# A change to a kernel

A Trainium2 kernel in raw Bass. Each change is traced through the code before it is run; then its result is given, and at the end why.

## The inputs

From the reference program:

~~~python
kernel_name = 'mk_hybrid_d2_jaxref_r8_c460b9'
~~~

The reference program's inputs, by name, type and shape:

~~~text
L0_attn_a_x: float32 [1, 2048, 256]
L0_attn_a_Wq: float32 [256, 256]
L0_attn_a_Wk: float32 [256, 256]
L0_attn_a_Wv: float32 [256, 256]
L0_attn_a_Wo: float32 [256, 256]
L0_attn_b_Wq: float32 [256, 256]
L0_attn_b_Wk: float32 [256, 256]
L0_attn_b_Wv: float32 [256, 256]
L0_attn_b_Wo: float32 [256, 256]
L0_ffn_w_gate: float32 [1024, 256]
L0_ffn_w_up: float32 [1024, 256]
L0_ffn_w_down: float32 [256, 1024]
L1_attn_a_W_attn: float32 [256, 768]
L1_attn_a_W_proj: float32 [256, 256]
L1_attn_a_lambda_q1: float32 [256]
L1_attn_a_lambda_k1: float32 [256]
L1_attn_a_lambda_q2: float32 [256]
L1_attn_a_lambda_k2: float32 [256]
L1_attn_b_Wkv: float32 [256, 64]
L1_attn_b_Wkup: float32 [64, 256]
L1_attn_b_Wvup: float32 [64, 256]
L1_attn_b_Wq: float32 [256, 256]
L1_attn_b_Wqr: float32 [256, 64]
L1_attn_b_Wkr: float32 [64, 64]
L1_attn_b_Wo: float32 [256, 256]
L1_ffn_weight: float32 [256, 256]
L1_ffn_scale: float32 [256]
~~~

## The kernel

This version passes the check below. Parts that the changes do not touch are left out, as marked.

~~~python
from contextlib import ExitStack
import numpy as np
import concourse.bass as bass
from concourse import mybir
F32 = mybir.dt.float32
F32R = mybir.dt.float32r
BF16 = mybir.dt.bfloat16
I32 = mybir.dt.int32
ALU = mybir.AluOpType
ACT = mybir.ActivationFunctionType
AX = mybir.AxisListType
P = 128
T, D, HID = 2048, 256, 1024
H, DH = 16, 16
NB = T // P
CH = 512
NC = T // CH
BPC = CH // P
KD = D // P
HG = 4
NG = H // HG
NP = HG // 2
VW = DH + 1
HALF = 64
SROWS = 3 * DH
KROWS = SROWS + 2
ROPE = 64
LATENT = 64
LN_EPS = 1e-5
EPS = 1e-7
LOWEST = -3.0e38
LAMBDA_INIT = 0.2
DIFF_SCALE = (D // H // 2) ** -0.5
MAX_NORM = 0.99
LAG = 2
SETS = 3
PAIRS = 2
SLOTS = 3
AR_RING = 5
STACK_STEP = 5
SLACK = 9.0
class Count:
    def __init__(self, base=0):
        self.base, self.k = base, 0
    def next(self):
        self.k += 1
        return self.base + self.k
class Layer:
    def __init__(self, name, causal, zeros, rope, sem):
        self.name, self.causal, self.zeros, self.rope = name, causal, zeros, rope
        self.units, self.chunk_first, self.chunk_last = [], [], []
# ... lines 52 to 58 left out
        self.n_group = self.n_unit // NG
        self.jobs = []
        for g in range(NG):
            for tb in range(NB):
                end = (tb + 1) * P if causal else T
                for i, s0 in enumerate(range(0, end, CH)):
                    w = min(CH, end - s0)
                    self.jobs += [(g, p, tb, i, s0, w, causal and s0 + w == end) for p in range(NP)]
        self.tiles = [(tb, i, s0, w) for g, p, tb, i, s0, w, _ in self.jobs if p == 0 and g == 0] if rope else []
        self.masked = [u for u in range(self.n_unit) if self.diagonal(u)]
        self.mask_no = {u: NP * n for n, u in enumerate(self.masked)}
        self.plan()
        s = lambda x: sem(f"{name}_{x}")
        self.stack_in = s("stack_in")
        self.ones_in = s("ones_in")
        self.max_rows_in = s("max_rows_in")
        self.rope_in = s("rope_in")
# ... lines 76 to 89 left out
    def diagonal(self, u):
        _, c, sb, off = self.units[u]
        return self.causal and sb >= BPC * c
    def plan(self):
        width = lambda u: (CH - self.units[u][3]) / CH
        ones, done_at = [], []
        for n, (g, p, tb, i, s0, w, diag) in enumerate(self.jobs):
            ones.append(((1.24 if self.rope else 1.14) * w / CH + (0.34 if self.rope else 0.1), ("max", n)))
            if n + 1 == len(self.jobs) or self.jobs[n + 1][2] // BPC != tb // BPC:
                cell = g * NC + tb // BPC
# ... lines 100 to 104 left out
        def two(cost, *step):
            nonlocal run
            twos.append((cost, step))
            run += cost
        for u in range(self.n_unit + LAG):
            if u in self.chunk_first:
                starts.append(run)
            if u < self.n_unit:
                for p in range(NP):
                    two((0.9 if self.rope else 0.3) * width(u) + 0.1, "score", u, p)
            if u >= LAG:
                two(1.05 * width(u - LAG) + 0.2, "pv", u - LAG)
# ... lines 117 to 119 left out
        for pt in points:
            while len(hull) > 1 and (hull[-1][1] - hull[-2][1]) * (pt[0] - hull[-2][0]) <= (pt[1] - hull[-2][1]) * (hull[-1][0] - hull[-2][0]):
                hull.pop()
            hull.append(pt)
        def target(x):
            for (x0, y0), (x1, y1) in zip(hull, hull[1:]):
                if x <= x1:
                    return y0 + (y1 - y0) * (x - x0) / (x1 - x0)
            return total
        steps, late, run, given, at = [], [], 0.0, 0.0, 0
        for cost, step in twos:
            while at < len(ones) and given < target(run + cost / 2):
                given += ones[at][0]
                steps.append(ones[at][1])
                at += 1
            if step[0] == "score" and step[1] in self.chunk_first and step[2] == 0:
                cell = self.chunk_first.index(step[1])
                while ("mtr", cell) in [x for _, x in ones[at:at + 200]]:
                    given += ones[at][0]
                    steps.append(ones[at][1])
                    at += 1
                if self.zeros:
                    if cell == 0:
                        steps.append(("rest",))
                    steps.append(("shift", cell))
            if late and late[0][0] <= run:
                steps.append(late.pop(0)[1])
            steps.append(step)
            run += cost
            if step[0] == "pv" and step[1] in self.chunk_last:
                assert not late
                cell = self.chunk_last.index(step[1])
                steps.append(("save", cell))
# ... lines 153 to 155 left out
TAKES = {"max": 2, "mtr": 1, "otr": 1}
def build(nc, a, out):
    nc.disable_value_cache = True
    ctx = ExitStack()
    with ctx:
        def sb(name, shape, dt=F32):
            return ctx.enter_context(nc.sbuf_tensor(name, shape, dt))
        def sem(name):
            return ctx.enter_context(nc.semaphore(name))
        def sb_at(name, shape, dt, offset):
            return nc.alloc_sbuf_tensor_at(name, shape, dt, offset=offset)
        def next_offset():
            return (nc.sbuf_base + 31) // 32 * 32
        X = sb("X", [P, NB, D])
        HT = sb("HT", [P, NC, KD, CH])
        ON = HT[:].rearrange("p c k t -> p (c k t)").rearrange("p (b d) -> p b d", d=D)
        VO = sb("VO", [P, NB * H * VW + 2 * DH - VW])
        VALL = VO[:, 0:NB * H * VW].rearrange("p (b h d) -> p b h d", h=H, d=VW)
        VALUES = VALL[:, :, :, 0:DH]
        v_tile = lambda b, h: VO[:, (b * H + h) * VW:(b * H + h) * VW + 2 * DH]
        q_at = next_offset()
        QR = sb("QR", [P, 2 * NP * T], F32R)
        QF = sb_at("QF", [P, 2 * NP * T], F32, q_at)
        k_at = next_offset()
        KR = sb("KR", [P, 2 * NP * T], F32R)
        KF = sb_at("KF", [P, 2 * NP * T], F32, k_at)
        PF = sb("PF", [P, SETS * HG * CH])
        PT = PF[:].rearrange("p (u j t) -> p u j t", u=SETS, j=HG)
        wa_at = next_offset()
        WA = sb("WA", [P, 6144])
        RQ = sb_at("RQ", [P, 2, T], F32R, wa_at)
        wb_at = next_offset()
        WB = sb("WB", [P, 4096])
        RK = sb_at("RK", [P, 2, T], F32R, wb_at)
        WC = sb("WC", [P, 3072])
        MASK = sb("MASK", [P, CH], BF16)
        JUNK = sb("JUNK", [P, BPC * D], BF16)
        OS = sb("OS", [P, CH])
        IDF = sb("IDF", [P, P])
        IDP = sb("IDP", [P, 2, P], BF16)
        MKP = sb("MKP", [P, 2, P], BF16)
        ONE = sb("ONE", [P, 1])
        CNT = sb("CNT", [P, NB])
        CNTI = sb("CNTI", [P, NB], I32)
        ZLAST = sb("ZLAST", [P, 1])
        MP = sb("MP", [P, NC + 1, NC, 2 * NP * BPC])
        MX = sb("MX", [P, NC, 2 * NP * BPC])
        MRH = sb("MRH", [2 * NP * BPC, P], F32R)
        MRL = sb("MRL", [2 * NP * BPC, P], F32R)
        EM = sb("EM", [P, 2, BPC, HG])
        TV = sb("TV", [P, 2, BPC, HG, DH])
        TZ = sb("TZ", [P, 2, BPC, HG])
        RZ = sb("RZ", [P, BPC, HG])
        ST = sb("ST", [P, BPC, 6])
        MV = sb("MV", [P, BPC, 2])
        NW = sb("NW", [P, 8, BPC])
        LAM = sb("LAM", [P, 8])
        QSC = sb("QSC", [P, 1])
        SEL = sb("SEL", [P, 2])
        PS = ctx.enter_context(nc.psum_tensor("PS", [P, 8 * CH], F32))
        bank = lambda b, n=CH, o=0: PS[:, b * CH + o:b * CH + o + n]
        GT = QF[:, 0:4096].rearrange("p (m t) -> p m t", t=CH)
        LNH = QF[:, 4096:6144].rearrange("p (x b d) -> p x b d", x=2, d=D)
        OT = QF[:, 6144:8192].rearrange("p (x k t) -> p x k t", x=2, k=KD)
        TH = PF[:, 0:1024].rearrange("p (x t) -> p x t", x=2)
        TA = PF[:, 1024:2048].rearrange("p (x t) -> p x t", x=2)
        Y2 = PF[:, 2048:3072].rearrange("p (b d) -> p b d", d=D)
        CUM = PF[:, 2048:4096].rearrange("p (x k t) -> p x k t", x=2, k=KD)
        CKV = PF[0:LATENT, 3072:4096].rearrange("p (x t) -> p x t", x=2)
        VH = PF[:, 4096:5120].rearrange("p (k t) -> p k t", k=KD)
        VS = PF[:, 5120:6144].rearrange("p (x t) -> p x t", x=2)
        STG = PF[:, 4096:6144].rearrange("p (x i t) -> p x i t", x=2, i=2)
        FS = PF[:, 0:(NB - 1) * D].rearrange("p (b d) -> p b d", d=D)
        TRI = PF[:, (NB - 1) * D:(NB - 1) * D + P]
        ONES = PF[:, (NB - 1) * D + P:NB * D]
        VREST = [WC[:, BPC * D * c:BPC * D * (c + 1)].rearrange("p (b d) -> p b d", d=D) for c in range(NC - 1)]
        VREST.append(WB[:, 0:BPC * D].rearrange("p (b d) -> p b d", d=D))
        COS = KF[0:ROPE, 4096:4096 + T]
        SIN = KF[0:ROPE, 4096 + T:4096 + 2 * T]
        RA = WA[0:ROPE, 5120:6144].rearrange("p (x t) -> p x t", x=2)
        WGT = WA[:, 0:2048].rearrange("p (k m) -> p k m", k=KD)
        WUT = WA[:, 2048:4096].rearrange("p (k m) -> p k m", k=KD)
        WDT = WA[:, 4096:6144].rearrange("p (m d) -> p m d", d=D)
        sq = lambda w, o: w[:, o:o + KD * D].rearrange("p (k n) -> p k n", k=KD)
        W0 = {x: sq(WB, 512 * i) for i, x in enumerate(("q", "k", "v", "o"))}
        WL = {x: sq(WB, 2048 + 512 * i) for i, x in enumerate(("q", "k", "v", "o"))}
        WAT = WB[:, 0:1536].rearrange("p (k n) -> p k n", k=KD)
        W1A = {"q": sq(WB, 1536), "k": sq(WB, 2048), "v": WAT[:, :, 2 * D:3 * D], "o": sq(WA, 4096)}
        W2 = {"q": sq(WC, 0), "o": sq(WC, 512)}
        WN = sq(WC, 1024)
        SCALE = WC[:, 1536:1792]
        WKV = WC[:, 1792:1920].rearrange("p (k n) -> p k n", k=KD)
        WQR = [WC[:, 1920 + 128 * i:2048 + 128 * i].rearrange("p (k n) -> p k n", k=KD) for i in range(2)]
        WKR = [WC[0:LATENT, 2176 + 64 * i:2240 + 64 * i] for i in range(2)]
        WKUP = WC[0:LATENT, 2304:2560]
        WVUP = WC[0:LATENT, 2560:2816]
        AR = [WA[:, 4096 + CH * n:4096 + CH * (n + 1)] for n in range(4)] + [WC[:, 1792:2304]]
        ARS = [HT[:, c].rearrange("p k t -> p (k t)") for c in range(NC)]
        NAT = {"gate": QF[:, 0:2048].rearrange("p (m d) -> p m d", d=D),
               "up": QF[:, 2048:4096].rearrange("p (m d) -> p m d", d=D),
               "down": QF[:, 6144:8192].rearrange("p (r m) -> p r m", r=KD)}
        NATL = {x: PF[:, 2048 + 512 * i:2048 + 512 * (i + 1)].rearrange("p (e d) -> p e d", e=KD) for i, x in enumerate(("q", "k", "v", "o"))}
        LV = WC[:, 2048:3072].rearrange("p (i d) -> p i d", d=D)
# ... lines 259 to 261 left out
        scr = {(L.name, w): nc.dram_tensor(f"parts_{L.name}_{w}", (2, D, T), F32, kind="Internal").ap()
               for L in (L0, L1, L2) for w in "qk"}
        scr_ar = nc.dram_tensor("rope_scores", (NB, P, T), F32, kind="Internal").ap()
        scr_r = {w: nc.dram_tensor(f"rope_parts_{w}", (2, ROPE, T), F32, kind="Internal").ap() for w in "qk"}
# ... lines 266 to 268 left out
        w0_in = sem("w0_in")
        w1_in = sem("w1_in")
        w2_in = sem("w2_in")
        lam_in = sem("lam_in")
        rope_tab_in = sem("rope_tab_in")
        const_ready = sem("const_ready")
        gp = sem("gp")
        d_ready, d_free = sem("d_ready"), sem("d_free")
        a_ready, a_free = sem("a_ready"), sem("a_free")
        tanh_ready = sem("tanh_ready")
        v_used = sem("v_used")
        norm_ready = sem("norm_ready")
        high_ready = sem("high_ready")
        rope_ready = sem("rope_ready")
        rope_split = sem("rope_split")
        fs_ready = sem("fs_ready")
        zero_last = sem("zero_last")
        wo1_in = sem("wo1_in")
        parts_out = [sem("parts_out0"), sem("parts_out1")]
        n2_ready, n2_tanh = sem("n2_ready"), sem("n2_tanh")
        lam_dots, lam_exp, lam_done = sem("lam_dots"), sem("lam_exp"), sem("lam_done")
        perm_done = sem("perm_done")
        l1w_free = sem("l1w_free")
        out_dma = sem("out_dma")
        vc = sem("vc")
        x_done = sem("x_done")
        ar_out = [sem(f"ar_out{i}") for i in range(NC)]
        ar_in = [sem(f"ar_in{i}") for i in range(AR_RING)]
        att = {"A": L0, "B": L1, "C": L2}
        def each(*kinds):
            return [(k, c) for k in kinds for c in range(NC)]
        def wave(*kinds):
            return [(kinds[i], c) for t in range(2 * len(kinds) + NC) for i in range(len(kinds)) for c in [t - 2 * i] if 0 <= c < NC]
        start = wave("in", "p0")
        start.insert(start.index(("p0", 0)) + 1, ("wt", 0))
        start.append(("rest", 0))
        PROGRAM = [("in", start), ("A", None), ("", wave("o0", "ffn", "lin", "ffn") + each("p1")), ("B", None),
                   ("", wave("o1", "hyp", "p2") + each("ar")), ("C", None), ("", wave("o2", "hypout"))]
        HAS_NORM = {"in", "o0", "ffn", "lin", "o1", "hyp", "o2"}
        OUTW = {"o0": W0["o"], "o1": W1A["o"], "o2": W2["o"], "lin": WL["o"]}
        PROJ = {"p0": (L0, W0, T ** -0.5), "p1": (L1, W1A, None), "p2": (L2, W2, (DH + ROPE) ** -0.5)}
        N_TRANSPOSED = 16
        BANKS = {"in": (0, 0), "wt": (0, N_TRANSPOSED), "rest": (0, NB // 2), "p0": (4, 2), "p1": (4, 2), "p2": (8, 3), "o0": (2, 2), "o1": (2, 2), "o2": (2, 2),
                 "ffn": (18, 0), "lin": (6, 2), "hyp": (2, 0), "hypout": (2, 0)}
        ar_banks = lambda c: (BPC * (c + 1), 0)
        D_COUNT, A_COUNT, HT_AT = {}, {}, []
        NORM_OF = {}
        d_total, a_total = 0, 0
        for kind, steps in PROGRAM:
            if steps is None:
                D_COUNT[kind], A_COUNT[kind] = d_total, a_total
                continue
            pending = False
            for i, (k, c) in enumerate(steps):
                steps[i] = (k, c, d_total, a_total)
                d_banks, a_banks = ar_banks(c) if k == "ar" else BANKS[k]
                d_total += d_banks
                a_total += a_banks
                if k == "wt":
                    wt_done = a_total
                if k == "rest":
                    rest_a0 = steps[i][3]
                if pending:
                    a_total += KD
                    HT_AT.append(a_total)
                pending = k in HAS_NORM
                if pending:
                    NORM_OF[k, c] = len(HT_AT)
        ar_place, ar_use = [], []
        for n, (tb, _, _, _) in enumerate(L2.tiles):
            ar_place.append(n % NC)
            ar_use.append(ar_place.count(ar_place[n]))
        L_KEY = {"a": "A", "b": "B", "c": "C"}
        block = ctx.enter_context(nc.Block())
        STACK_DMAS = 16 * 12
        ROW_DMAS = 16 * 8
        ROPE_DMAS = 16 * 8
        PARTS_ORDER = [("q", 0), ("q", 1), ("k", 0), ("k", 1)]
        N_CONST = 9
        ROPE_PARTS = ((0, 0), (0, 1), (1, 0))
        passed = {n: sem(f"passed_{n}") for n in ("sp", "pool", "dve")}
        def settled(name, engine):
            engine.sem_inc(passed[name], 1)
        @block.sync
        def _(sp):
# ... lines 354 to 364 left out
            for i, x in enumerate(("lq1", "lk1", "lq2", "lk2")):
                sp.dma_start(LV[:, i, :], a[x].partition_broadcast(P)).then_inc(lam_in, 16)
            sp.dma_start(SEL[:], a["rows"]).then_inc(lam_in, 16)
            parts, rope_parts = Count(), Count()
            parts_at = {}
            def project(kind, c, d0):
                L = PROJ[kind][0]
                t = slice(c * CH, (c + 1) * CH)
                tiles = [(scr[L.name, w][:, e * P:(e + 1) * P, t], P) for w, e in PARTS_ORDER]
                if L.rope:
                    tiles += [(scr_r[w][:, :, t], ROPE) for w in "qk"]
                for i, (dst, rows) in enumerate(tiles):
                    if i == 0 and c > 0:
                        parts_in_dram(L, c - 1)
                    n = parts.next() - 1
                    if rows == P:
                        sp.wait_ge(d_free, d0 + i + 1)
                    else:
                        sp.wait_ge(rope_split, rope_parts.next())
                    sp.dma_start(dst.rearrange("i f t -> f i t"), STG[0:rows, n % 2, :, :]).then_inc(parts_out[n % 2], 16)
                    if (kind, c, i) == ("p0", 1, 0):
                        sp.wait_ge(a_free, wt_done)
                        sp.wait_ge(const_ready, N_CONST)
                    if c > 0:
                        load_chunk(L, c - 1, range(3 * i // len(tiles), 3 * (i + 1) // len(tiles)))
                        if L.rope and i < 4:
                            load_rope(L, c - 1, range(i, i + 1))
                parts_at[L.name, c] = parts.k
            def load_stacks(L, group, parity, t=slice(0, T), pieces=range(3)):
                for n in pieces:
                    for dst, w, i in ((QR, "q", (0, 0, 1)[n]), (KR, "k", (0, 1, 0)[n])):
                        x = scr[L.name, w][i, bass.ds(group * (HG * DH), HG * DH), t].rearrange("(q h d) t -> h d q t", q=NP, h=2)
                        for h in range(2):
                            rows = slice(HALF * h + n * DH, HALF * h + (n + 1) * DH)
                            y = dst[rows, bass.ds(parity * (NP * T), NP * T)].bitcast(F32)
                            sp.dma_start(y.rearrange("d (q t) -> d q t", q=NP)[:, :, t], x[h]).then_inc(L.stack_in, 16)
            def parts_in_dram(L, c):
                for i in range(2):
                    sp.wait_ge(parts_out[i], 16 * ((parts_at[L.name, c] + 1 - i) // 2))
            def load_chunk(L, c, pieces=range(3)):
                if c > 0 and len(pieces) and pieces[0] == 0:
                    sp.wait_ge(L.stack_in, c * STACK_DMAS)
                load_stacks(L, 0, 0, slice(c * CH, (c + 1) * CH), pieces)
            def max_rows(L, parity, c, ring):
                sp.wait_ge(L.slot_free, ring)
                settled("sp", sp)
                for i, src in enumerate((MRH, MRL)):
                    for x in range(2 * NP):
                        h, q = x // NP, x % NP
                        row = HALF * h + SROWS + i
                        dst = QR[row:row + 1, bass.ds(parity * (NP * T) + (q * T + c * CH), CH)].bitcast(F32)
                        sp.dma_start(dst.rearrange("o (b t) -> o b t", t=P), src[x * BPC:(x + 1) * BPC, :].bitcast(F32))\
                            .then_inc(L.max_rows_in, 16)
            def ar_load(L, n):
                tb, i, s0, w = L.tiles[n % len(L.tiles)]
                sp.dma_start(AR[n % AR_RING][:, 0:w], scr_ar[tb, :, s0:s0 + w]).then_inc(ar_in[n % AR_RING], 16)
            def attention_steps(L):
# ... lines 422 to 424 left out
                for g in range(2, NG):
                    for i in range(3):
                        stacks[(g - 1) * L.n_group - 1 + STACK_STEP * i] = (g, i)
                for step in L.steps:
                    if step[0] in TAKES:
                        ring += TAKES[step[0]]
                    if step[0] == "mtr":
                        g, c = divmod(step[1], NC)
                        max_rows(L, g & 1, c, ring)
                    if L.rope and step[0] == "max" and L.jobs[step[1]][1] == NP - 1:
                        n = step[1] // NP + AR_RING
                        if n < n_tiles:
                            sp.wait_ge(L.slot_free, ring)
                            settled("sp", sp)
                            ar_load(L, n)
                    if step[0] == "pv" and step[1] in stacks:
                        g, i = stacks[step[1]]
                        if i == 0:
                            sp.wait_ge(L.pv_done, (g - 1) * L.n_group)
                            sp.wait_ge(L.stack_in, (g - 1 + NC) * STACK_DMAS)
                            settled("sp", sp)
                        load_stacks(L, g, g & 1, pieces=range(i, i + 1))
            def load_rope(L, c, pieces=range(4)):
                if c > 0 and pieces[0] == 0:
                    sp.wait_ge(L.rope_in, c * ROPE_DMAS)
                t = slice(c * CH, (c + 1) * CH)
                for n in pieces:
                    dst, w, i = ((RQ, "q", 0), (RK, "k", 0), (RQ, "q", 1), (RK, "k", 1))[n]
                    for h in range(2):
                        sp.dma_start(dst[HALF * h:HALF * (h + 1), i, t].bitcast(F32), scr_r[w][i, :, t]).then_inc(L.rope_in, 16)
            def rope_tiles(L, c, d0):
                if c == 0:
                    parts_in_dram(L, NC - 1)
                    load_rope(L, NC - 1)
                for n, (tb, i, s0, w) in enumerate(L.tiles):
                    if tb // BPC == c:
                        d0 += 1
                        sp.wait_ge(d_free, d0)
                        sp.dma_start(scr_ar[tb, :, s0:s0 + w], ARS[ar_place[n]][:, 0:w]).then_inc(ar_out[ar_place[n]], 16)
            def attention(L):
                if not L.rope:
                    parts_in_dram(L, NC - 1)
                load_chunk(L, NC - 1)
                if L.name == "b":
                    sp.wait_ge(d_free, D_COUNT["B"])
                    sp.dma_start(W1A["o"], km(a["proj"])).then_inc(wo1_in, 16)
                if L.rope:
                    half = NP * T
                    sp.dma_start(KR[SROWS:KROWS, half:2 * half].bitcast(F32), KR[SROWS:KROWS, 0:half].bitcast(F32)).then_inc(L.ones_in, 16)
                    for i in range(NC):
                        sp.wait_ge(ar_out[i], 16 * ar_place.count(i))
                    for n in range(AR_RING):
                        ar_load(L, n)
                sp.wait_ge(L.stack_in, NC * STACK_DMAS)
                load_stacks(L, 1, 1)
                attention_steps(L)
            for kind, steps in PROGRAM:
                if steps is None:
                    attention(att[kind])
                    if kind == "A":
                        sp.wait_ge(L0.pv_done, L0.n_unit)
                        for dst, src in ((W2["q"], km(a["L1b_q"])), (W2["o"], km(a["L1b_o"])), (WN, km(a["hyp_w"])),
                                         (SCALE, a["hyp_scale"].partition_broadcast(P)),
                                         (WKV, km(a["kv"])), (WKUP, a["kup"]), (WVUP, a["vup"])):
                            sp.dma_start(dst, src).then_inc(w2_in, 16)
                        half = ROPE // 2
                        for i in range(2):
                            for h in range(2):
                                o = half * (h if i == 0 else 1 - h)
                                dst = slice(o, o + half)
                                src = slice(half * h, half * (h + 1))
                                sp.dma_start(WQR[i][:, :, dst], km(a["qr"])[:, :, src]).then_inc(w2_in, 16)
                                sp.dma_start(WKR[i][:, dst], a["kr"][:, src]).then_inc(w2_in, 16)
                    continue
                for k, c, d0, a0 in steps:
                    if (k, c) == ("p1", 0):
                        sp.wait_ge(l1w_free, 1)
                        sp.dma_start(WAT, km(a["attn"])).then_inc(w1_in, 16)
                    if (k, c) == ("p2", 0):
                        sp.wait_ge(L1.pv_done, L1.n_unit)
                        sp.dma_start(COS, a["cos"]).then_inc(rope_tab_in, 16)
                        sp.dma_start(SIN, a["sin"]).then_inc(rope_tab_in, 16)
                    if k in PROJ:
                        project(k, c, d0)
                    if k == "ar":
# ... lines 510 to 516 left out
        def _(pool):
            g_ = nc.gpsimd
            order = Count()
            def link(ins):
                ins.then_inc(gp, 1)
                pool.wait_ge(gp, order.next())
            consts = Count()
            def constant(ins):
                ins.then_inc(const_ready, 1)
                pool.wait_ge(const_ready, consts.next())
# ... lines 527 to 530 left out
            constant(g_.affine_select(out=MASK[:, CH - P:CH], in_=MASK[:, CH - P:CH], compare_op=ALU.is_ge, fill=LOWEST,
                                      base=0, pattern=[[-1, P]], channel_multiplier=1))
            for rows in (slice(0, HALF), slice(HALF, P)):
                link(g_.memset(IDP[rows], 0.0))
                ins = g_.affine_select(out=IDP[rows], in_=IDP[rows], compare_op=ALU.not_equal, fill=1.0, base=0,
                                       pattern=[[HALF, 2], [-1, P]], channel_multiplier=1)
                link(ins) if rows.start == 0 else constant(ins)
                link(g_.memset(MKP[rows], 0.0))
                ins = g_.affine_select(out=MKP[rows], in_=MKP[rows], compare_op=ALU.is_ge, fill=LOWEST, base=0,
                                       pattern=[[HALF, 2], [-1, P]], channel_multiplier=1)
                link(ins) if rows.start == 0 else constant(ins)
            constant(g_.memset(ONE[:], 1.0))
            constant(g_.memset(VO[:], 1.0))
# ... lines 544 to 546 left out
            constant(g_.affine_select(out=ZLAST[:], in_=ZLAST[:], compare_op=ALU.is_ge, fill=LOWEST, base=P - 2,
                                      pattern=[[0, 1]], channel_multiplier=-1))
            link(g_.memset(KR[HALF // 2:HALF, :].bitcast(F32), 1.0))
            constant(g_.memset(KR[HALF + HALF // 2:P, :].bitcast(F32), 1.0))
            def suffixes():
                pool.wait_ge(a_free, rest_a0)
                link(g_.memset(TRI, 1.0))
                link(g_.affine_select(out=TRI, in_=TRI, compare_op=ALU.is_gt, fill=0.0, base=0,
                                      pattern=[[-1, P]], channel_multiplier=1))
                link(g_.memset(ONES, 1.0))
                sums = FS.rearrange("p b (h d) -> p b h d", d=DH)
                g_.tensor_copy(sums[:, NB - 2], VALUES[:, NB - 1]).then_inc(fs_ready, 1)
                for n, b in enumerate(range(NB - 3, -1, -1)):
                    pool.wait_ge(fs_ready, n + 1)
                    g_.tensor_tensor(sums[:, b], sums[:, b + 1], VALUES[:, b + 1], ALU.add).then_inc(fs_ready, 1)
            def attention_steps(L):
                for step in L.steps:
                    if step[0] == "shift":
# ... lines 565 to 573 left out
                        g_.tensor_tensor(TZ[:, c % 2], EM[:, c % 2], count, ALU.mult).then_inc(L.rest_ready, 1)
                    if step[0] == "score" and L.diagonal(step[1]):
                        _, u, q = step
                        off = L.units[u][3]
# ... lines 578 to 582 left out
            for kind, steps in PROGRAM:
                if steps is None:
                    L = att[kind]
                    if L.zeros:
                        suffixes()
                        pool.sem_inc(L.rest_used, 2)
# ... lines 589 to 591 left out
                for k, c, d0, a0 in steps:
                    if (k, c) == ("p1", 0):
                        pool.wait_ge(w1_in, 16)
                        half = D // 2
                        for n, w in enumerate(("q", "k")):
                            for i in range(2):
                                dst = W1A[w].rearrange("p k (h i d) -> p k h i d", i=2, d=DH // 2)[:, :, :, i, :]
                                o = (2 * i + n) * half
                                src = WAT[:, :, o:o + half].rearrange("p k (h d) -> p k h d", d=DH // 2)
                                for kk in range(KD):
                                    g_.tensor_copy(dst[:, kk], src[:, kk]).then_inc(perm_done, 1)
        @block.tensor
        def _(pe):
            mm = nc.tensor.matmul
            nd, na = Count(), Count()
            def d_bank():
                n = nd.next() - 1
                if n >= 4:
                    pe.wait_ge(d_free, n - 3)
                return n % 4
            def a_bank():
                n = na.next() - 1
                if n >= 4:
                    pe.wait_ge(a_free, n - 3)
                return 4 + n % 4
            def over_k(dst, left, right, n=KD):
                for k in range(n):
                    ins = mm(dst, left(k), right(k), start=k == 0, stop=k == n - 1)
                return ins
            def rope_product(dst, h, left, l0, m, right, r0, n, r, start=True):
                rows = slice(HALF * h, HALF * (h + 1))
                i, k = ROPE_PARTS[r]
                return mm(dst, left[rows, i, l0:l0 + m], right[rows, k, r0:r0 + n], start=start and r == 0, stop=r == len(ROPE_PARTS) - 1)
# ... lines 625 to 643 left out
            def norm_transposes(n):
                pe.wait_ge(norm_ready, n + 1)
                for k in range(KD):
                    b = a_bank()
                    for i in range(BPC):
                        ins = nc.tensor.transpose(bank(b, P, i * P), LNH[:, n % 2, i, k * P:(k + 1) * P], IDF[:])
                    ins.then_inc(a_ready, 1)
            def token_major(left, right, n_k, ring, ready, wide=2):
                for h in range(BPC // 2):
                    b = ring()
                    for i in range(2):
                        ins = over_k(bank(b, D, i * D), lambda k: left(k, 2 * h + i), right, n_k)
                    ins.then_inc(ready, 1)
            def main(k, c, d0, a0):
# ... lines 658 to 662 left out
                ht = lambda kk: HT[:, c, kk, :]
                blk = lambda i: slice(i * P, (i + 1) * P)
                if k not in ("o0", "o1", "o2"):
                    pe.wait_ge(a_free, HT_AT[norm_of[c]])
                if k in ("p0", "p1"):
                    L, W, _ = PROJ[k]
                    if (k, c) == ("p0", 0):
                        pe.wait_ge(w0_in, 16 * 4)
                    if (k, c) == ("p1", 0):
                        pe.wait_ge(perm_done, 4 * KD)
                    for w, e in PARTS_ORDER:
# ... lines 674 to 676 left out
                if k == "p2":
                    L, W, _ = PROJ[k]
# ... lines 679 to 694 left out
                    token_major(lambda kk, i: CKV[:, c % 2, blk(i)], lambda kk: WVUP, 1, a_bank, a_ready)
                if k in ("o0", "o1", "o2"):
                    for kk in range(KD):
                        b = a_bank()
# ... lines 699 to 702 left out
                    token_major(lambda kk, i: OT[:, c % 2, kk, blk(i)], lambda kk: OUTW[k][:, kk, :], KD, d_bank, d_ready)
                if k == "ffn":
                    for m in range(HID // P):
                        for W in (WGT, WUT):
                            b = d_bank()
                            over_k(bank(b), lambda kk: W[:, kk, m * P:(m + 1) * P], ht).then_inc(d_ready, 1)
                    for h in range(BPC // 2):
                        b = d_bank()
                        for i in range(2):
                            for m in range(HID // P):
                                if h == 0 and i == 0:
                                    pe.wait_ge(d_free, d0 + 2 * m + 2)
                                ins = mm(bank(b, D, i * D), GT[:, m, blk(2 * h + i)], WDT[:, m, :], start=m == 0, stop=m == HID // P - 1)
                        ins.then_inc(d_ready, 1)
                if k == "lin":
                    for e in range(KD):
                        for w in ("v", "k", "q"):
# ... lines 720 to 733 left out
            def rest_products():
                for n in range(NB // 2):
                    x = a_bank()
                    for i in range(2):
                        b = 2 * n + i
                        dst = bank(x, D, i * D)
                        if b < NB - 1:
                            pe.wait_ge(fs_ready, NB - 1 - b)
                            mm(dst, ONES, FS[:, b], start=True, stop=False)
                        ins = mm(dst, TRI, VALUES[:, b], start=b == NB - 1, stop=True)
                    ins.then_inc(a_ready, 1)
            def max_pair(L, n, slots):
                g, p, tb, i, s0, w, diag = L.jobs[n]
                masked = diag and not L.rope
                t0 = (g % 2 * NP + p) * T
                for h in range(2):
                    rows = slice(HALF * h, HALF * h + SROWS)
                    if slots[h][1]:
                        pe.wait_ge(L.slot_free, slots[h][1])
                    ins = mm(bank(slots[h][0], w), QR[rows, t0 + tb * P:t0 + (tb + 1) * P], KR[rows, t0 + s0:t0 + s0 + w],
                             start=True, stop=not masked)
                    if not masked:
                        ins.then_inc(L.slot_ready, 1)
                if masked:
                    for r in range(2):
                        for h in range(2):
                            rows = slice(HALF * h, HALF * (h + 1))
                            ins = mm(bank(slots[h][0], P, w - P), IDP[rows, r, :], MKP[rows, r, :], start=False, stop=r == 1)
                            if r == 1:
                                ins.then_inc(L.slot_ready, 1)
            def attention(L):
                pe.wait_ge(d_free, D_COUNT[L_KEY[L.name]])
                pe.wait_ge(a_free, rest_a0 if L.zeros else A_COUNT[L_KEY[L.name]])
                pe.wait_ge(const_ready, N_CONST)
                ring = Count()
                for step in L.steps:
                    if step[0] in TAKES:
                        slots = []
                        for _ in range(TAKES[step[0]]):
                            n = ring.next()
                            slots.append(((n - 1) % SLOTS, n - SLOTS if n > SLOTS else None))
                        slot = slots[0][0]
                        if step[0] != "max" and slots[0][1]:
                            pe.wait_ge(L.slot_free, slots[0][1])
                    if step[0] == "rest":
                        rest_products()
                    if step[0] == "max":
                        job = step[1]
                        g, _, tb, i = L.jobs[job][:4]
                        if g > 0 and tb == 0 and i == 0 and L.jobs[job][1] == 0:
                            pe.wait_ge(L.stack_in, (NC + g) * STACK_DMAS)
                        if g == 0 and tb % BPC == 0 and i == 0 and L.jobs[job][1] == 0:
                            pe.wait_ge(L.stack_in, (tb // BPC + 1 if L.causal else NC) * STACK_DMAS)
                        max_pair(L, job, slots)
                    if step[0] == "mtr":
                        pe.wait_ge(L.neg_ready, step[1] + 1)
                        nc.tensor.transpose(bank(slot, P)[0:2 * NP * BPC], MX[:, step[1] % NC, :], IDF[:]).then_inc(L.slot_ready, 1)
                    if step[0] == "otr":
                        pe.wait_ge(L.out_saved, step[1] + 1)
                        for i in range(BPC):
                            ins = nc.tensor.transpose(bank(slot, P, i * P), OS[:, i * P:(i + 1) * P], IDF[:])
                        ins.then_inc(L.slot_ready, 1)
                    if step[0] == "score":
                        _, u, q = step
                        g, c, sb_, off = L.units[u]
                        t0 = (g % 2 * NP + q) * T
                        if u in L.chunk_first and q == 0:
                            pe.wait_ge(L.max_rows_in, (g * NC + c + 1) * ROW_DMAS)
                        if L.zeros and (u, q) == (0, 0):
                            pe.wait_ge(a_free, A_COUNT["A"])
                        if L.rope and (u, q) == (L.n_group, 0):
                            pe.wait_ge(L.ones_in, 16)
                        n = NP * u + q
                        if n >= PAIRS:
                            pe.wait_ge(L.exp_done, n - PAIRS + 1)
                        dst = [bank(SLOTS + 2 * (n % PAIRS) + h, CH - off) for h in range(2)]
                        for h in range(2):
                            rows = slice(HALF * h, HALF * h + KROWS)
                            ins = mm(dst[h], KR[rows, t0 + sb_ * P:t0 + (sb_ + 1) * P], QR[rows, t0 + c * CH + off:t0 + (c + 1) * CH],
                                     start=True, stop=not L.rope)
                            if not L.rope:
                                ins.then_inc(L.score_ready, 1)
                        if L.rope:
                            for r in range(len(ROPE_PARTS)):
                                for h in range(2):
                                    ins = rope_product(dst[h], h, RK, sb_ * P, P, RQ, c * CH + off, CH - off, r, start=False)
                                    if r == len(ROPE_PARTS) - 1:
                                        ins.then_inc(L.score_ready, 1)
                    if step[0] == "pv":
                        u = step[1]
                        g, c, sb_, off = L.units[u]
                        first, last = u in L.chunk_first, u in L.chunk_last
                        if first and u > 0:
                            pe.wait_ge(L.out_saved, g * NC + c)
                        if L.diagonal(u):
                            pe.wait_ge(L.mask_done, L.mask_no[u] + NP)
                        else:
                            pe.wait_ge(L.exp_done, NP * (u + 1))
                        for j in range(HG):
                            ins = mm(PS[32 * j:32 * j + 2 * DH, 7 * CH + off:8 * CH], v_tile(sb_, HG * g + j), PT[:, u % SETS, j, off:CH],
                                     start=first, stop=last, tile_position=(0, 32 * j), skip_group_check=True)
                        ins.then_inc(L.pv_done, 1)
                pe.wait_ge(L.slot_free, ring.k)
                pe.wait_ge(L.out_saved, NG * NC)
            pe.wait_ge(const_ready, 1)
            norms = Count()
            norm_of = {}
            for kind, steps in PROGRAM:
                if steps is None:
                    attention(att[kind])
                    continue
                pending = None
                if kind == "" and steps[0][0] == "o1":
                    pe.wait_ge(w2_in, 16 * 15)
                    pe.wait_ge(wo1_in, 16)
                for k, c, d0, a0 in steps:
                    if k != "in":
                        main(k, c, d0, a0)
                    if pending is not None:
                        norm_transposes(pending)
                    pending = norms.next() - 1 if k in HAS_NORM else None
                    if pending is not None:
                        norm_of[c] = pending
                assert pending is None
            assert (nd.k, na.k) == (d_total, a_total)
        @block.scalar
        def _(act):
            sc = nc.scalar
            na, nd = Count(), Count()
            c_tanh, c_v, c_n2 = Count(), Count(), Count()
            def take(dst, src_of, scale=1.0, rows=P):
                n = na.next() - 1
                act.wait_ge(a_ready, n + 1)
                src = src_of(4 + n % 4)
                if scale == 1.0:
                    return sc.copy(dst, src)
                return sc.mul(dst, src, scale)
            def weight_copies():
                for w in (WGT, WUT):
                    for k in range(KD):
                        for m in range(2):
                            take(w[:, k, m * CH:(m + 1) * CH], bank).then_inc(a_free, 1)
                for m in range(4):
                    take(WDT[:, 2 * m:2 * m + 2, :], lambda b: bank(b).rearrange("p (m d) -> p m d", d=D)).then_inc(a_free, 1)
                for w in ("q", "k", "v", "o"):
                    take(WL[w], lambda b: bank(b).rearrange("p (k e) -> p k e", k=KD)).then_inc(a_free, 1)
            def main(k, c, d0, a0):
                if k == "wt":
                    weight_copies()
                if k == "lin":
                    for e in range(KD):
                        n = c_v.next()
                        if n > 2:
                            act.wait_ge(v_used, n - 2)
                        take(VS[:, n % 2, :], bank).then_inc(a_free, 1)
                if k in ("o0", "o1", "o2"):
                    for kk in range(KD):
                        take(OT[:, c % 2, kk, :], bank, 1.0 - LAMBDA_INIT if k == "o1" else 1.0).then_inc(a_free, 1)
                if k == "p2":
                    take(CKV[:, c % 2, :], lambda b: bank(b)[0:LATENT]).then_inc(a_free, 1)
                if k == "rest":
                    act.wait_ge(lam_dots, 1)
                    sc.activation(LAM[:, 2:4], LAM[:, 4:6], ACT.Exp).then_inc(lam_exp, 1)
                    for n in range(NB // 2):
                        b = 2 * n % BPC
                        take(VREST[n // 2][:, b:b + 2, :], lambda x: bank(x).rearrange("p (b d) -> p b d", d=D)).then_inc(a_free, 1)
                if k in ("p0", "p1", "p2"):
                    L, W, scale = PROJ[k]
                    for i, (w, e) in enumerate(PARTS_ORDER):
                        if (w, scale, c, e) == ("q", None, 0, 0):
                            act.wait_ge(lam_done, 1)
                        factor = 1.0 if w == "k" else QSC[:] if scale is None else float(scale)
                        n = parts.next() - 1
                        if n >= 2:
                            act.wait_ge(parts_out[n % 2], 16 * (n // 2))
                        act.wait_ge(d_ready, d0 + i + 1)
                        sc.activation(STG[:, n % 2, 0, :].bitcast(F32R), bank((d0 + i) % 4), ACT.Copy, scale=factor).then_inc(high_ready, 1)
                    if L.rope:
                        for _ in "qk":
                            n = parts.next() - 1
# ... lines 914 to 918 left out
                    for h in range(2):
                        b0 = BPC * c + 2 * h
                        take(VALUES[:, b0:b0 + 2].rearrange("p b h d -> p (b h) d"),
                             lambda b: bank(b).rearrange("p (x d) -> p x d", d=DH)).then_inc(a_free, 1)
                if k == "ffn":
                    for m in range(HID // P):
                        n = c_tanh.next()
# ... lines 926 to 934 left out
            def norm_copies(c):
                for k in range(KD):
                    take(HT[:, c, k, :], bank).then_inc(a_free, 1)
            gates = []
            for kind, steps in PROGRAM:
                if steps is None:
                    L = att[kind]
# ... lines 942 to 974 left out
        def _(dve):
# ... lines 976 to 979 left out
            def link(*ins):
                for i in ins:
                    i.then_inc(vc, 1)
                    order.k += 1
                dve.wait_ge(vc, order.k)
            def bank_in():
                n = nd.next() - 1
                dve.wait_ge(d_ready, n + 1)
                return n % 4
            def rsqrt(dst, src, tmp):
                link(v.tensor_scalar(dst.bitcast(I32), src.bitcast(I32), 1, None, ALU.logical_shift_right))
                link(v.tensor_scalar(dst.bitcast(I32), dst.bitcast(I32), -1.0, float(0x5F3759DF), ALU.mult, ALU.add))
                for _ in range(3):
                    link(v.scalar_tensor_tensor(out=tmp, in0=dst, scalar=-0.5, in1=src, op0=ALU.mult, op1=ALU.mult))
                    link(v.tensor_tensor(tmp, tmp, dst, ALU.mult))
                    link(v.scalar_tensor_tensor(out=dst, in0=tmp, scalar=1.5, in1=dst, op0=ALU.add, op1=ALU.mult))
            norms = Count()
            def norm(c):
                n = norms.next() - 1
                link(*[v.bn_stats(ST[:, i, :], X[:, BPC * c + i, :]) for i in range(BPC)])
                link(*[v.bn_aggr(MV[:, i, :], ST[:, i, :]) for i in range(BPC)])
                link(v.tensor_scalar(NW[:, 0, :], MV[:, :, 1], LN_EPS, None, ALU.add))
                rsqrt(NW[:, 1, :], NW[:, 0, :], NW[:, 2, :])
                if n >= 2:
                    dve.wait_ge(a_free, HT_AT[n - 2])
                for i in range(BPC):
                    ins = v.tensor_scalar(LNH[:, n % 2, i, :], X[:, BPC * c + i, :], MV[:, i, 0:1], NW[:, 1, i:i + 1],
                                          ALU.subtract, ALU.mult)
                ins.then_inc(norm_ready, 1)
            def residual(c):
                for h in range(2):
                    b = bank_in()
                    x = X[:, BPC * c + 2 * h:BPC * c + 2 * h + 2, :]
                    ins = v.tensor_tensor(x, bank(b).rearrange("p (b d) -> p b d", d=D), x, ALU.add)
                    ins.then_inc(d_free, 1)
                    order_x(ins)
            def order_x(ins):
                dve.wait_ge(d_free, nd.k)
            def low_part(rows, n, src, factor):
                dve.wait_ge(high_ready, n + 1)
                return v.scalar_tensor_tensor(out=STG[0:rows, n % 2, 1, :].bitcast(F32R), in0=src, scalar=factor,
                                              in1=STG[0:rows, n % 2, 0, :], op0=ALU.mult, op1=ALU.subtract)
            def main(k, c, d0, a0):
# ... lines 1023 to 1092 left out
                if k in ("hyp", "hypout"):
# ... lines 1094 to 1103 left out
                    link(v.tensor_tensor(NW[:, 3, :], NW[:, 0, :], NW[:, 1, :], ALU.mult))
                    v.tensor_scalar(NW[:, 4, :], NW[:, 3, :], EPS, None, ALU.max).then_inc(n2_ready, 1)
                    dve.wait_ge(n2_ready, c_n2.next())
                    link(v.tensor_scalar(NW[:, 6, :], NW[:, 4, :], EPS, None, ALU.add))
# ... lines 1108 to 1125 left out
            def attention_steps(L):
                ring, chain = Count(), Count()
                def clink(ins):
                    ins.then_inc(L.chain, 1)
                    dve.wait_ge(L.chain, chain.next())
                for step in L.steps:
# ... lines 1132 to 1162 left out
                    if step[0] == "mtr":
# ... lines 1164 to 1166 left out
                        src = bank(slot, P)[0:2 * NP * BPC]
                        v.tensor_scalar(MRH[:], src, -1.0, None, ALU.mult).then_inc(L.rows_high, 1)
                        dve.wait_ge(L.rows_high, count + 1)
                        v.scalar_tensor_tensor(out=MRL[:], in0=src, scalar=-1.0, in1=MRH[:].bitcast(F32), op0=ALU.mult, op1=ALU.subtract)\
# ... lines 1171 to 1194 left out
            def lambdas():
                dve.wait_ge(lam_in, 16 * 5)
                link(*[v.tensor_tensor_reduce(out=JUNK[:, i * D:(i + 1) * D], in0=LV[:, 2 * i, :], in1=LV[:, 2 * i + 1, :], scale=1.0, scalar=0.0,
                                              op0=ALU.mult, op1=ALU.add, accum_out=LAM[:, i:i + 1]) for i in range(2)])
                v.tensor_copy(LAM[:, 4:6], LAM[:, 0:2]).then_inc(lam_dots, 1)
                dve.wait_ge(lam_exp, 1)
                link(v.tensor_tensor(LAM[:, 6:7], LAM[:, 2:3], LAM[:, 3:4], ALU.subtract))
                link(v.tensor_scalar(LAM[:, 6:7], LAM[:, 6:7], LAMBDA_INIT, -DIFF_SCALE, ALU.add, ALU.mult))
                link(v.tensor_scalar(LAM[:, 7:8], SEL[:, 0:1], DIFF_SCALE, None, ALU.mult))
                v.scalar_tensor_tensor(out=QSC[:], in0=SEL[:, 1:2], scalar=LAM[:, 6:7], in1=LAM[:, 7:8], op0=ALU.mult,
                                       op1=ALU.add).then_inc(lam_done, 1)
            def attention(L):
                link(v.memset(MP[:], LOWEST))
                if L.zeros:
                    link(v.memset(MP[:, NC], 0.0))
                    link(v.tensor_copy(MP[:, NC, NC - 1, BPC - 1::BPC], ZLAST[:].to_broadcast([P, 2 * NP])))
                if L.rope:
                    dve.wait_ge(a_free, A_COUNT[L_KEY[L.name]])
                    for i in range(NC):
                        dve.wait_ge(ar_out[i], 16 * ar_place.count(i))
                attention_steps(L)
# ... lines 1216 to 1230 left out
_NAMES = {"x": "L0_attn_a_x", "L0a_q": "L0_attn_a_Wq", "L0a_k": "L0_attn_a_Wk", "L0a_v": "L0_attn_a_Wv", "L0a_o": "L0_attn_a_Wo",
# ... lines 1232 to 1237 left out
def _shape_constants():
    inv = (1.0 / np.power(np.float32(10000.0), np.arange(0, ROPE, 2, dtype=np.float32) / np.float32(ROPE))).astype(np.float32)
    angle = np.outer(inv, np.arange(T, dtype=np.float32)).astype(np.float32)
    cos, sin = np.cos(angle).astype(np.float32), np.sin(angle).astype(np.float32)
    first = (np.arange(P) % DH < DH // 2).astype(np.float32)
    return {"cos": np.concatenate([cos, cos]), "sin": np.concatenate([-sin, sin]), "rows": np.stack([first, 1 - first], 1)}
def kernel(**inputs):
    import concourse.bacc as bacc
    from concourse.bass_utils import run_bass_kernel_spmd
    nc = bacc.Bacc("TRN2", target_bir_lowering=False, num_devices=1)
    given = {k: np.ascontiguousarray(inputs[n]) for k, n in _NAMES.items()}
    given.update(_shape_constants())
    arrays = {f"in_{k}": np.ascontiguousarray(x) for k, x in given.items()}
    aps = {k: nc.dram_tensor(f"in_{k}", x.shape, mybir.dt.from_np(x.dtype), kind="ExternalInput").ap() for k, x in given.items()}
    out = nc.dram_tensor("out_0", (1, T, D), F32, kind="ExternalOutput").ap()
    build(nc, aps, out)
    return run_bass_kernel_spmd(nc, [arrays], core_ids=[0]).results[0]["out_0"]
~~~

## The check

Each version is built for the chip and then run in the instruction-level simulator with its race detector on. The run must end, and the outputs must be finite and agree with the reference within bounds. A version can fail by a data race, a semaphore race, a deadlock, NaN or inf, wrong values, a read of memory that it has not written, or a refusal by the build. The simulator fills memory that was never written with NaN and refuses most reads of bytes that still belong to an earlier tile.

## Change 1, to the kernel above

~~~diff
--- before.py
+++ after.py
@@ -214,7 +214,7 @@
         SEL = sb("SEL", [P, 2])
         PS = ctx.enter_context(nc.psum_tensor("PS", [P, 8 * CH], F32))
         bank = lambda b, n=CH, o=0: PS[:, b * CH + o:b * CH + o + n]
-        GT = QF[:, 0:4096].rearrange("p (m t) -> p m t", t=CH)
+        GT = KF[:, 4096:8192].rearrange("p (m t) -> p m t", t=CH)
         LNH = QF[:, 4096:6144].rearrange("p (x b d) -> p x b d", x=2, d=D)
         OT = QF[:, 6144:8192].rearrange("p (x k t) -> p x k t", x=2, k=KD)
         TH = PF[:, 0:1024].rearrange("p (x t) -> p x t", x=2)
@@ -302,7 +302,7 @@
         start = wave("in", "p0")
         start.insert(start.index(("p0", 0)) + 1, ("wt", 0))
         start.append(("rest", 0))
-        PROGRAM = [("in", start), ("A", None), ("", wave("o0", "ffn", "lin", "ffn") + each("p1")), ("B", None),
+        PROGRAM = [("in", start), ("A", None), ("", wave("o0", "ffn", "lin", "ffn", "p1")), ("B", None),
                    ("", wave("o1", "hyp", "p2") + each("ar")), ("C", None), ("", wave("o2", "hypout"))]
         HAS_NORM = {"in", "o0", "ffn", "lin", "o1", "hyp", "o2"}
         OUTW = {"o0": W0["o"], "o1": W1A["o"], "o2": W2["o"], "lin": WL["o"]}
~~~

### Trace

1. Hunk 1 moves `GT` from `QF[:, 0:4096]` to `KF[:, 4096:8192]`, still 128 partitions, 8 slices of 512 fp32. `KF` aliases `KR`, so this is the parity-1 half of the key stacks. Hunk 2 replaces `wave("o0", "ffn", "lin", "ffn") + each("p1")` by one wave with `p1` as fifth kind; this alters the bank counts `D_COUNT`, `A_COUNT`, `HT_AT`, and when `STG`, `WAT`, `W1A` and the parity-0 stacks are written.

2. New order. In `wave`, c = t - 2i. `o0` runs at t=0..3, first `ffn` at 2..5, `lin` at 4..7, second `ffn` at 6..9, `p1` at 8..11, and `range(14)` covers all. At t=8 comes `("ffn",2)` then `("p1",0)`; at t=9 `("ffn",3)`, `("p1",1)`; then `("p1",2)`, `("p1",3)`. Does any `p1` precede its norm? `("p1",0)` needs the norm of the second `ffn` chunk 0, issued at t=6, its transposes after the next step. `("p1",1)` needs t=7, `("p1",3)` t=9, whose transposes follow `("p1",1)`. The last step is `p1`, so `assert pending is None` holds. All counts are rebuilt by the loop over `PROGRAM`. Closed.

3. Do early stack loads hit `GT`? `project` at c=1 calls `load_chunk(L, 0, ...)`, which writes `load_stacks(L, 0, 0, ...)`: within columns 0..4095 of `QR` and `KR`. `("ffn",3)` uses `GT`, now at `KF` columns 4096..8191. No overlap; with the old `GT` in `QF` 0..4095 there would have been. `LNH` and `OT` are in `QF` 4096..8191, also clear of parity 0.

4. Weights under interleaving. `WAT` is `WB` 0..1535 and `W1A` q, k cover `WB` 1536..2559, over `W0["o"]` and `WL["q"]`. The last `lin` precedes `("p1",0)` and the remaining `ffn` uses `WA` only. The load waits on `l1w_free`, whose increment is in a left-out part of `main`; that point stays unsettled. `W1A["o"]` overlaps `WDT`, but its load waits `d_free` at `D_COUNT["B"]`, after every `ffn`. `STG` is `PF` 4096..6143, while `TH`, `TA` are `PF` 0..2047: no overlap with the remaining `ffn`.

5. Is `GT` ordered against attention on `KR` parity 1? The first `ffn` products come after layer A's PE work, and the Trainium skill states that MATMULs complete in program order, so a `d_ready` from `ffn` means A's score reads are done. Afterwards `load_stacks(L, 1, 1)` follows `stack_in >= NC * STACK_DMAS`, which includes chunk 3, itself after `("p1",3)` and hence after the PE reads of `GT`. Ordered; no race appears there.

6. Which rows of `KR` parity 1 hold something that must survive the `ffn`? The pool runs `g_.memset(KR[HALF // 2:HALF, :].bitcast(F32), 1.0)` and the same for `KR[96:128]`, once, over all 8192 columns. SROWS=48 and KROWS=50, so the score matmul takes `rows = slice(HALF * h, HALF * h + KROWS)`: 0..49 and 64..113. Rows 48, 49, 112, 113 of `KR` must be 1.0, to add the max rows that `max_rows` puts into `QR`.

7. Do the stack loads restore them? `load_stacks` writes `HALF * h + n * DH` for n=0..2: partitions 0..47 and 64..111. Rows 48, 49, 112, 113 are untouched. The only printed restoration is `KR[SROWS:KROWS, half:2 * half]` copied from the first half, under `if L.rope`, that is, for layer C, and only rows 48..49. PE waits `ones_in` only for rope too. For "b", `attention` restores nothing.

8. Follow it: `ffn` uses `GT[:, m, blk(2 * h + i)]` for m=0..7 as a full-partition contraction operand against `WDT`, so all 128 partitions must be written with gated activations across columns 4096..8191. Layer B, g=0: t0 = q*2048, parity 0, ones intact. g=1: t0 = 4096 + q*2048; `KR[48:50]` and `KR[112:114]` hold activations, so each score gets activation times minus max instead of minus max. That shift varies with the key, so softmax does not cancel it. g=3 fails likewise. Layer C's g=1 and 3 also lack rows 112..113.

9. Kind of failure: the bytes were written and the accesses ordered, so neither a race nor an unwritten read follows. The factors are finite activations; overflow of the exponential is possible if scores are large, but ordinary scores stay finite. Half of layer B's head groups get wrong softmax weights, which reach the output through `o1`. Wrong values are the certain finding; the unseen `l1w_free` point ranks below it. Forecast: finite but wrong output.

Verdict before the run: it gives wrong values (chance of passing: 5 in 100).

### Result

The version read memory that it had not written, or went out of bounds.

~~~text
RuntimeError: Attempt to read data for sbuf tensor KR (id: 11) accessed memory that's potentially conflicting with
  - KF_50 (line 166, 
~~~

## Trying a fix

Steps 7 and 8 found it: layer B's group 1 scores read rows 48, 49, 112 and 113 of `KR` (id 11), left holding `GT`. `KF_50` is that alias, made at line 166 in `sb_at`; the message is cut there. Layer B needs both row pairs restored, with PE waiting.

~~~diff
--- before.py
+++ after.py
@@ -469,7 +469,10 @@
                     sp.wait_ge(d_free, D_COUNT["B"])
                     sp.dma_start(W1A["o"], km(a["proj"])).then_inc(wo1_in, 16)
+                if L.name != "a":
+                    half = NP * T
+                    for h in range(2):
+                        ones = slice(HALF * h + SROWS, HALF * h + KROWS)
+                        sp.dma_start(KR[ones, half:2 * half].bitcast(F32), KR[ones, 0:half].bitcast(F32)).then_inc(L.ones_in, 16)
                 if L.rope:
-                    half = NP * T
-                    sp.dma_start(KR[SROWS:KROWS, half:2 * half].bitcast(F32), KR[SROWS:KROWS, 0:half].bitcast(F32)).then_inc(L.ones_in, 16)
                     for i in range(NC):
                         sp.wait_ge(ar_out[i], 16 * ar_place.count(i))
@@ -802,6 +805,6 @@
                         if L.zeros and (u, q) == (0, 0):
                             pe.wait_ge(a_free, A_COUNT["A"])
-                        if L.rope and (u, q) == (L.n_group, 0):
-                            pe.wait_ge(L.ones_in, 16)
+                        if L.name != "a" and (u, q) == (L.n_group, 0):
+                            pe.wait_ge(L.ones_in, 2 * 16)
                         n = NP * u + q
                         if n >= PAIRS:
~~~

The copies write through `KR` and take ones from parity 0, which `GT` never touches. In layer B they follow `d_free` at `D_COUNT["B"]`, after every `GT` read; in layer C they follow layer B's `pv_done`. Two copies give 32, which PE awaits before group 1; group 3 keeps the rows. No space is added. A race in left-out lines of the interleaved `p1` remains possible, but a pass is likely. Chance of passing: 85 in 100.

The patched version passed the check.

The run confirms that the refusal is gone and the outputs agree with the reference; the patched version was not run on a chip. The patch cures the fault and keeps both lines of the change. In layer C the copy of rows 112 and 113 repeats layer B's, since `COS` and `SIN` reach only partitions 0..63. No run tested the copies and the longer wait apart.

## Why change 1 failed

The deciding rule is the check's: it refuses most reads of bytes that still belong to an earlier tile. Before the change `GT` lay in `QF`, whose score rows `load_stacks` and `max_rows` rewrite. `COS` and `SIN` touched `KF` partitions 0..63 only, and the rope copy restored 48 and 49. By the code a chip would be harmed: activations would multiply the max rows in place of ones (not run).

The trace in hindsight. Steps 6 to 8 found the real cause; step 9 named the wrong failure. It says "the bytes were written and the accesses ordered, so neither a race nor an unwritten read follows". That counted any write as enough, without asking under which name. `KF = sb_at("KF", [P, 2 * NP * T], F32, k_at)` is a tensor separate from `KR`, so the refusal comes before any output is compared.

Step 1 errs on `D_COUNT` and `A_COUNT`: the new wave holds the same steps, so these totals stay as they were. Only the order changes, and with it `HT_AT` and the counts at which single steps start. Step 4 omits that `VH` and `VS` occupy the same `PF` 4096..6143 as `STG`. The wave places the last `lin` at t=7 and the first `p1` at t=8, but list order alone is not completion. The patched version keeps that overlap and passed. Step 8's remark about layer C and rows 112 and 113 is sound, and the patched version restores them.

To carry over. When a scratch view moves onto an aliased buffer, list the rows that later reads take but reloads do not rewrite. If their last write came through the other tensor's name, expect this checker to refuse the read before wrong values can appear.
